# A change to a kernel

A Trainium2 kernel in raw Bass. Each change is traced through the code before it is run; then its result is given, and at the end why.

## The inputs

From the reference program:

~~~python
kernel_name = 'mk_perceiver_d1_seqx_r4_9c2898'
~~~

The reference program's inputs, by name, type and shape:

~~~text
x: float32 [16, 64, 1024]
ctx_4096: float32 [16, 1024, 1024]
L0_xattn_x1_scale: float32 [1]
L0_xattn_x1_zp: float32 [1]
L0_xattn_x2_scale: float32 [1]
L0_xattn_x2_zp: float32 [1]
L0_attn_Wqkv: float32 [1024, 1088]
L0_attn_Wo: float32 [1024, 1024]
L0_ffn_weight: float32 [1024, 1024]
L0_ffn_bias: float32 [1024]
L0_ffn_gate_w: float32 [8, 1024]
L0_ffn_in_channel_scale: float32 [8, 1024]
L0_ffn_out_channel_scale: float32 [8, 1024]
~~~

## The kernel

This version passes the check below. Parts that the changes do not touch are left out, as marked.

~~~python
from contextlib import ExitStack
import numpy as np
import concourse.bass as bass
from concourse import mybir
F32 = mybir.dt.float32
F16 = mybir.dt.float16
BF16 = mybir.dt.bfloat16
U8 = mybir.dt.uint8
FP8 = mybir.dt.float8e4
I16 = mybir.dt.int16
I32 = mybir.dt.int32
ALU = mybir.AluOpType
ACT = mybir.ActivationFunctionType
AX = mybir.AxisListType
P = 128
B, S, H = 16, 64, 1024
TILES = B * S // P
NH, D = 32, 32
NQKV = NH * D + 2 * D
KT = H // P
E = 8
HALF = 512
# ... lines 23 to 33 left out
def bias_factors():
    base = 2.0 ** (-2.0 ** (-(np.log2(NH) - 3)))
    slopes = (base ** np.arange(1, NH + 1, dtype=np.float64)).astype(np.float32)
    slopes = slopes.reshape(2, 2, 2, 2, 2).transpose(2, 0, 3, 1, 4).reshape(2, NH // 2)
    pos = np.arange(S, dtype=np.float32)
    d = pos[None, :] - pos[:, None]
    mask = np.where(d <= 0, np.float32(0), np.float32(NEG_INF)).astype(np.float32)
    return np.concatenate([np.repeat(slopes, S, axis=0), np.tile(d, (2, 1)), np.tile(mask, (2, 1))], axis=1)
class Step:
# ... lines 43 to 45 left out
    def is_step(self, *steps):
        return self.i in steps
# ... lines 48 to 67 left out
class Chain:
    def __init__(self, e, sem):
        self.e, self.sem, self.n = e, sem, 0
    def link(self, ins):
        ins.then_inc(self.sem, 1)
        self.n += 1
        self.e.wait_ge(self.sem, self.n)
# ... lines 75 to 86 left out
def build(nc, x, context, wqkv, wo, w_t, bias, quant_in, small_in, scales_in, out):
    ctx = ExitStack()
    with ctx:
        def sb(name, shape, dt):
            return ctx.enter_context(nc.sbuf_tensor(name, shape, dt))
        def sem(name):
            return ctx.enter_context(nc.semaphore(name))
        Wqkv = [sb(f"Wqkv_{p}", [P, KT, NQKV], F16) for p in ("hi", "lo")]
# ... lines 95 to 100 left out
        alibi_sb = sb("alibi_sb", [P, NH // 2 * S], F32)
        bias_sb = sb("bias_sb", [P, H], F32)
        small_sb = sb("small_sb", [P, 4 + KT * E + NH // 2 + 2 * S], F32)
        gate_sb = small_sb[:, 4:4 + KT * E].rearrange("p (k e) -> p k e", e=E)
        bias_parts = small_sb[:, 4 + KT * E:]
        slopes_sb, dist_sb, mask_sb = bias_parts[:, 0:NH // 2], bias_parts[:, NH // 2:NH // 2 + S], bias_parts[:, NH // 2 + S:]
        sign_sb, lower_sb, pair_sb = small_sb[0:4 * E, 0:1], small_sb[0:4 * E, 1:2], small_sb[:, 2:4]
# ... lines 108 to 110 left out
        ident_h = sb("ident_h", [P, P], F16)
        zfrac = sb("zfrac", [P, 3, S], BF16)
# ... lines 113 to 134 left out
        qT = [sb(f"qT_{p}", [P, 2, KT, S], F16) for p in ("hi", "lo")]
        kbd = [sb(f"kbd_{p}", [P, 2, 2 * S], F16) for p in ("hi", "lo")]
        vbd = [[sb(f"vbd{k}_{p}", [P, 2, 2 * D], F16) for p in ("hi", "lo")] for k in range(2)]
        Pr = sb("Pr", [P, 2, NH // 2 * S], F32)
        PT = [sb(f"PT_{p}", [P, 2, HALF], F16) for p in ("hi", "lo")]
# ... lines 140 to 151 left out
        C = ctx.enter_context(nc.psum_tensor("C", [P, 2, HALF], F32))
        T = ctx.enter_context(nc.psum_tensor("T", [P, 2, HALF], F32))
        R = ctx.enter_context(nc.psum_tensor("R", [P, 4, HALF], F32))
        s_quant = sem("s_quant")
        s_const = sem("s_const")
        s_alibi = sem("s_alibi")
# ... lines 158 to 167 left out
        s_whi = sem("s_whi")
# ... lines 169 to 212 left out
        s_is = sem("s_is")
        s_xs = sem("s_xs")
# ... lines 215 to 231 left out
        wt_v = w_t.rearrange("(k p) n -> p k n", p=P)
        def uses(t, c):
            return t * 2 + c // RING + (2 if t > 1 else 0)
        def weight_uses(kind):
            return uses(1, ITEMS - 1) + {"wo": 1, "ffn": 2}[kind]
        def weight_piece(k):
            return ring[:, k, :].rearrange("p (k n) -> p k n", k=2)
        def piece(t, h, b):
            return t * 4 + 2 * h + b
        def heads(h, b):
            return Pr[:, b, h * HALF:(h + 1) * HALF]
        def by_head(h, b):
            return heads(h, b).rearrange("p (g k) -> p g k", k=S)
        def of_heads(h, b):
            return mx[:, b, 8 * h:8 * h + 8]
        def to_heads(h, b):
            return of_heads(h, b).unsqueeze(2).broadcast_to([P, 8, S])
        def scores_to(t, h):
            return R[:, 2:4, :] if t < 2 and h == 1 else R[:, 0:2, :]
# ... lines 251 to 257 left out
        def project_to(m, n):
            return C[:, 1 - n, :] if m == 0 else R[:, n, :]
        def query_to(i, n):
            return C[:, 1 - n, :] if i == 1 else R[:, 2 + n, :]
        def ffn_to(t, n):
            return C[:, n, :] if t == TILES - 2 else R[:, 2 + n, :]
        last_sums = (R[:, 2, :], C[:, 0, 0:HALF // 2], C[:, 1, 0:HALF // 2])
        last_cols = (slice(0, HALF), slice(HALF, 3 * HALF // 2), slice(3 * HALF // 2, H))
        last_rows = (slice(0, 2), slice(2, 4), slice(4, KT))
        def last_scales(c):
            return R[:, 3, :] if c == 2 else T[:, Step(TILES).bank(f"is{c}"), 0:HALF // 2]
        block = ctx.enter_context(nc.Block())
        @block.sync
        def _(e):
            def load_piece(slot, use, dst, src):
                at_least(e, s_rf[slot], use)
                e.dma_start(dst, src).then_inc(s_ld[slot], 16)
            def load_context(t, first, count):
                for c in range(first, first + count):
                    pair, b = divmod(c, 2)
                    src = ctx_v[t * 2 + b:t * 2 + b + 1, :, 2 * pair:2 * pair + 2, :]
                    load_piece(c % RING, uses(t, c),
                               ring[:, c % RING, :].rearrange("p (k n) -> p k n", k=2),
                               src.rearrange("o p k n -> (o p) k n"))
            def turn_over(t):
                e.wait_ge(s_a, t + 1)
                at_least(e, s_ctx, t * 4)
                e.dma_start_transpose(out=aT[:, :, :], in_=a16[:, :]).then_inc(s_aT, 16)
            e.dma_start(quant[:, :], quant_in).then_inc(s_quant, 16)
            def loads(t):
                load_context(t, 0, 4)
                if t == 0:
                    e.dma_start(X[1][:, :], x_v[1]).then_inc(s_x[1], 16)
                load_context(t, 4, 2)
                if t == 1:
                    e.wait_ge(s_prep, 3)
                    e.dma_start(X[2][:, :], x_v[2]).then_inc(s_x[0], 16)
                if t == 3:
                    turn_over(t)
# ... lines 297 to 303 stand in the diff
            loads(0)
            for k in range(KT):
                e.dma_start(wqkv_raw[k], wqkv_v[:, k, :]).then_inc(s_lw[k], 16)
# ... lines 307 to 319 stand in the diff
            for t in range(3, TILES):
                loads(t)
            def store(t, cols):
                e.dma_start(out_v[t, :, cols], X[t % XBUFS][:, cols]).then_inc(s_out, 16)
            e.wait_ge(s_y, (TILES - 1) * 2)
            store(TILES - 2, slice(0, H))
            for n in range(2):
                e.wait_ge(s_y, (TILES - 1) * 2 + n + 1)
                store(TILES - 1, last_cols[n])
            e.wait_ge(s_end, 1)
            store(TILES - 1, last_cols[2])
            e.wait_ge(s_out, 16 * (TILES + 2))
        dq = 1.0 / (C_W * C_LN)
        @block.gpsimd
        def _(e):
            chain = Chain(e, s_pool)
            link = chain.link
            e.memset(rs[:, 3:4], 0.0).then_inc(s_warm, 1)
            e.memset(bfill[:, BRING * H // 2:], BASE_PAIR).then_inc(s_fill, 1)
            for m in (ident, ident_h):
                link(e.memset(m[:, :], 0.0))
                link(e.affine_select(out=m[:, :], in_=m[:, :], compare_op=ALU.not_equal,
                                     fill=1.0, base=0, pattern=[[-1, P]], channel_multiplier=1))
            for hi, lo in vbd:
                link(e.memset(hi[:, :, :], 0.0))
                link(e.memset(lo[:, :, :], 0.0))
            for k, value in enumerate((-0.5, EPS)):
                link(e.memset(consts[:, k:k + 1], value))
            e.nop().then_inc(s_init, 1)
            def inv_std(k, t):
                e.wait_ge(s_st[k], t + 1)
                link(e.tensor_tensor(rstd[k][:, 0:1], mv[k][:, 1:2], consts[:, 1:2], ALU.add))
                e.tensor_tensor(rstd[k][:, 1:2], rstd[k][:, 0:1], consts[:, 0:1], ALU.pow)\
                    .then_inc(s_rstd[k], 1)
            def with_row_sum(t):
                e.wait_ge(s_row, t + 1)
                x_t = X[t % XBUFS]
                e.tensor_tensor(x_t[:, :], x_t[:, :], rowsum[:, 1:2].broadcast_to([P, H]), ALU.add)\
                    .then_inc(s_xc, 1)
            def with_bias(m):
                if m == 0:
                    e.wait_ge(s_bias, 16)
                e.wait_ge(s_xl2, m + 1 + (m == TILES - 1))
                x_m = X[m % XBUFS]
                e.tensor_tensor(x_m[:, :], x_m[:, :], bias_sb[:, :], ALU.add).then_inc(s_x2b, 1)
            def total(t, n):
                cols, x_t = slice(n * HALF, (n + 1) * HALF), X[t % XBUFS]
                e.wait_ge(s_fe, t * 2 + n + 1)
                if n == 0:
                    e.wait_ge(s_x2b, t + 1)
                e.tensor_tensor(x_t[:, cols], x_t[:, cols], XL[:, cols], ALU.add).then_inc(s_y, 1)
# ... lines 371 to 384 stand in the diff
                inv_std(0, 1)
# ... lines 386 to 392 stand in the diff
                inv_std(0, 2)
                subtract_max(e, 0, 1, 0)
                subtract_max(e, 0, 1, 1)
                normalize(0, 0, 0)
                normalize(0, 0, 1)
# ... lines 398 to 404 stand in the diff
                normalize(1, 0, 1)
                subtract_max(e, 1, 1, 0)
                subtract_max(e, 1, 1, 1)
# ... lines 408 to 413 stand in the diff
                inv_std(1, 2)
                total(0, 0)
                total(0, 1)
            def opening(s):
                m = s.i - 1
                subtract_max(e, m, 1, 1)
                normalize(m, 1, 0)
                normalize(m, 1, 1)
                with_bias(s.i - 2)
                total(s.i - 2, 0)
                inv_std(1, s.i)
                if s.next:
                    inv_std(0, s.i + 1)
                total(s.i - 2, 1)
            def burst(s):
                if not s.is_step(2):
                    inv_std(2, s.i - 1)
                if s.next:
                    with_row_sum(s.i + 1)
# ... lines 433 to 435 left out
            def tail(s, last):
# ... lines 437 to 446 left out
                for n in range(2):
                    cols = last_cols[n]
                    e.wait_ge(s_fe, t * 2 + n + 1)
                    e.tensor_tensor(x_t[:, cols], x_t[:, cols], XL[:, cols], ALU.add).then_inc(s_y, 1)
            run_steps(entry, step_0, step_1, opening, burst, tail)
        @block.scalar
        def _(e):
            def hi_part(dst, src, scale, done):
                e.activation(dst, src, ACT.Identity, scale=scale).then_inc(done, 1)
            def load_x(t):
                if t < XBUFS:
                    e.wait_ge(s_prep, 3)
                else:
                    e.wait_ge(s_out, 16 * (t - XBUFS + 1))
                e.dma_start(X[t % XBUFS][:, :], x_v[t]).then_inc(s_x[t % 2], 16)
            def conv(t, c):
                slot, use = c % RING, uses(t, c)
                e.wait_ge(s_ld[slot], (use + 1) * 16)
                before = (t - 1) * 4 + 4 if c < 2 else (t - 1) * 4 + c // 2 + 1
                at_least(e, s_ctx, before if c < BRING else t * 4 + 1)
                e.activation(b8[:, c % BRING, :], ring[:, slot, :], ACT.Identity, scale=qR2,
                             bias=qZ2).then_inc(s_rf[slot], 1)
            def wqkv_hi(first, count):
                for k in range(first, first + count):
                    e.wait_ge(s_lw[k], 16)
                    e.activation(Wqkv[0][:, k, :], wqkv_raw[k], ACT.Identity, scale=C_W).then_inc(s_whi, 1)
            def wo_hi(k):
                e.wait_ge(s_ld[k], (weight_uses("wo") + 1) * 16)
                if k == 0:
                    e.wait_ge(s_wlo, KT)
                e.activation(Wo[0][:, 2 * k:2 * k + 2, :], weight_piece(k), ACT.Identity, scale=C_W)\
                    .then_inc(s_whi, 1)
            def sign(k):
                e.wait_ge(s_ld[k], (weight_uses("ffn") + 1) * 16)
                e.activation(sgn[:, 2 * k:2 * k + 2, :], weight_piece(k), ACT.Sign, scale=1.0,
                             saturate=False).then_inc(s_rf[k], 1)
            def exp(t, h, b):
                e.wait_ge(s_sub[b], t * 2 + h + 1)
                e.activation(heads(h, b), heads(h, b), ACT.Exp).then_inc(s_exp, 1)
            def outscale_copy(s):
# ... lines 487 to 491 left out
                e.activation(XL[:, :], R[:, 0:2, :].rearrange("p a n -> p (a n)"), ACT.Identity)\
# ... lines 493 to 503 left out
            def o_hi(s, h):
                m = s.i - 1
                e.wait_ge(s_pv, m * 4 + 2 * h + 2)
                at_least(e, s_wo, m * 2)
                e.activation(attT_half(0, h), T[:, s.bank(f"O{h}"), :]
                             .rearrange("p (b g t) -> p b g t", b=2, t=S),
                             ACT.Identity, scale=C_ATT).then_inc(s_ohi, 1)
# ... lines 511 to 516 left out
            def k_copy(s):
                e.wait_ge(s_kv, s.i + 1)
                at_least(e, s_Tk, s.i)
                e.activation(k_sb[:, :].rearrange("p (r d) -> p r d", r=4),
                             C[:, 0, 0:D].unsqueeze(1).broadcast_to([P, 4, D]), ACT.Identity,
                             scale=dq).then_inc(s_k, 1)
            def v_copy(s):
# ... lines 524 to 526 left out
                for b in range(2):
                    for h in range(2):
                        last = e.activation(hi[h * S:(h + 1) * S, b, h * D:(h + 1) * D],
                                            C[b * S:(b + 1) * S, 0, D:2 * D], ACT.Identity, scale=dq)
# ... lines 531 to 536 left out
            def q_hi(s, c):
                e.wait_ge(s_qT, s.i * 2 + c + 1)
                at_least(e, s_sc, s.i * 2)
                hi_part(qT[0][:, :, 4 * c:4 * c + 4, :].rearrange("p b g t -> p b (g t)"),
                        query_to(s.i, c).rearrange("p (b q) -> p b q", b=2), dq, s_qhi)
            def k_hi(s):
                e.wait_ge(s_Tk, s.i + 1)
                if s.is_step(0):
                    e.wait_ge(s_const, 16)
                at_least(e, s_sc, s.i * 2)
                for j in range(2):
                    last = e.activation(kbd[0][:, :, j * S:(j + 1) * S],
# ... lines 549 to 557 left out
            def router_exp(s):
                m = s.i - 1
                e.wait_ge(s_nmx, m + 1)
                e.activation(rt[:, E:2 * E], rl[:, 0:E], ACT.Exp, bias=rs[:, 0:1]).then_inc(s_rexp, 1)
            def rt_copy(s):
                m = s.i - 1
                e.wait_ge(s_rT, m + 1)
                at_least(e, s_os, m)
                hi_part(rT[:, :], T[0:4 * E, s.bank("rT"), :].bitcast(F16)[:, 0:P], 1.0,
                        s_free[s.bank("rT")])
            def xs_hi(s, c):
                m = s.i - 1
                e.wait_ge(s_xs, m * 2 + c + 1)
                if c == 0:
# ... lines 572 to 577 stand in the diff
            e.wait_ge(s_prep, 1)
            def entry():
                conv(0, 0)
                conv(0, 1)
                conv(0, 2)
                t0_copy(Step(-1))
                conv(0, 3)
                conv(0, 4)
                conv(0, 5)
            def step_0(s):
                conv(0, 6)
                wqkv_hi(0, 2)
                t0_copy(s)
                wqkv_hi(2, 2)
                t1_hi(s, 0)
                t1_hi(s, 1)
                wqkv_hi(4, 4)
                for c in range(3):
                    conv(1, c)
                k_copy(s)
                q_hi(s, 0)
                k_hi(s)
                q_hi(s, 1)
                v_copy(s)
                conv(1, 4)
# ... lines 603 to 647 stand in the diff
                t2_copy(s, 0)
                t2_copy(s, 1)
                conv(2, 5)
                router_exp(s)
                conv(2, 6)
                rt_copy(s)
                conv(2, 7)
                xs_hi(s, 0)
                xs_hi(s, 1)
                conv(3, 0)
                outscale_copy(ahead)
# ... lines 659 to 664 stand in the diff
                    load_x(s.i + 1)
                conv(s.i, 7)
                exp(m, 1, 0)
                pt_hi(s, 0, 0)
                pt_hi(s, 0, 1)
                exp(m, 1, 1)
                o_hi(s, 0)
                outscale_copy(s)
                if s.next:
                    conv(s.i + 1, 0)
                    conv(s.i + 1, 1)
                pt_hi(s, 1, 0)
                pt_hi(s, 1, 1)
                if s.next:
                    conv(s.i + 1, 2)
                o_hi(s, 1)
                t1_hi(s, 0)
                t1_hi(s, 1)
                if s.next:
                    conv(s.i + 1, 3)
                store(s)
            def burst(s):
                if s.next and not s.is_step(2):
                    conv(s.i + 1, 4)
                k_copy(s)
                v_copy(s)
# ... lines 691 to 715 stand in the diff
                t = TILES - 1
                exp(t, 1, 0)
                pt_hi(s, 0, 0)
                pt_hi(s, 0, 1)
                exp(t, 1, 1)
                outscale_copy(s)
                o_hi(s, 0)
                pt_hi(s, 1, 0)
                pt_hi(s, 1, 1)
                o_hi(s, 1)
                t2_copy(s, 0)
                t2_copy(s, 1)
                router_exp(s)
                rt_copy(s)
# ... lines 730 to 736 left out
        def _(e):
            chain = Chain(e, s_dve)
            link = chain.link
            def lo_part(dst, src, hi, scale, done):
                if scale == 1.0:
                    e.tensor_tensor(dst, src, hi, ALU.subtract).then_inc(done, 1)
                else:
                    e.scalar_tensor_tensor(dst, src, scale, hi, ALU.mult, ALU.subtract)\
# ... lines 745 to 747 left out
            link(e.reciprocal(qR2, qS2))
            link(e.tensor_scalar(qZ2s, qZ2, BASE, None, ALU.add))
            e.tensor_tensor(qS12, qS1, qS2, ALU.mult).then_inc(s_prep, 1)
            e.wait_ge(s_prep, 1)
            link(e.reciprocal(qR1, qS1))
            link(e.tensor_scalar(zi32[:, :], qZ1, 0.0, 255.0, ALU.max, ALU.min))
            link(e.tensor_copy(qZi, zi32[:, :]))
            link(e.tensor_tensor(qF, qZi, qZ1, ALU.subtract))
            link(e.tensor_scalar(zflag[:, :], qF, 0.0, None, ALU.not_equal))
            link(e.scalar_tensor_tensor(qC, qZ2s, -1.0, qS12, ALU.mult, ALU.mult))
            link(e.tensor_scalar(qKf, qF, float(H), None, ALU.mult))
            link(e.tensor_copy(zfrac[:, 0, :], qF.broadcast_to([P, S])))
            link(e.tensor_tensor(qT1, qF, zfrac[:, 0, 0:1], ALU.subtract))
            link(e.tensor_copy(zfrac[:, 1, :], qT1.broadcast_to([P, S])))
            link(e.tensor_tensor(qT2, qT1, zfrac[:, 1, 0:1], ALU.subtract))
            e.tensor_copy(zfrac[:, 2, :], qT2.broadcast_to([P, S])).then_inc(s_prep, 1)
            e.wait_ge(s_prep, 2)
            def wqkv_lo(first, count):
                for k in range(first, first + count):
                    e.wait_ge(s_whi, k + 1)
                    lo_part(Wqkv[1][:, k, :], wqkv_raw[k], Wqkv[0][:, k, :], C_W, s_wlo)
            def wo_lo(k):
# ... lines 770 to 775 stand in the diff
                    e.wait_ge(s_scales, 32)
                part, raw = scales[:, k, :], scales_raw[k]
                link(e.tensor_copy(part, raw))
                link(e.tensor_scalar(part, part, sign_sb, None, ALU.mult))
                last = e.scalar_tensor_tensor(part, raw, lower_sb, part, ALU.mult, ALU.add)
                if k == 0:
                    link(last)
                else:
                    last.then_inc(s_prep, 1)
            def conv(t, c):
                e.wait_ge(s_ld[c % RING], (uses(t, c) + 1) * 16)
                e.wait_ge(s_ctx, t * 4 + 1 if c >= BRING else (t - 1) * 4 + c // 2 + 1)
                e.tensor_scalar(b8[:, c % BRING, :], ring[:, c % RING, :], qR2, qZ2, ALU.mult, ALU.add)\
                    .then_inc(s_rf[c % RING], 1)
            def half_stats(k, src, h):
                link(e.bn_stats(st[k][:, h, :], src[:, h * HALF:(h + 1) * HALF]))
# ... lines 792 to 796 left out
            def norm(k, t, dst, src, ins_done):
                e.wait_ge(s_rstd[k], t + 1)
                ins = e.tensor_scalar(dst[:, :], src[:, :], mv[k][:, 0:1], rstd[k][:, 1:2],
                                      ALU.subtract, ALU.mult)
                ins_done(ins)
            def norm0_rows(t):
                at_least(e, s_T1, {0: 0, 1: 0, 2: 2}.get(t, 2 * t))
                e.wait_ge(s_rstd[0], t + 1)
                link(e.tensor_scalar(tok[:, :], x_in(t)[:, :], mv[0][:, 0:1], rstd[0][:, 1:2],
                                     ALU.subtract, ALU.mult))
                at_least(e, s_T0, min(t, 2))
                at_least(e, s_aT, 16 * (t - 2))
                link(e.tensor_scalar(aq, tok[:, :], qR1, qZ1, ALU.mult, ALU.add))
            def norm0_quant(t):
                link(e.tensor_scalar(aq, aq, 0.0, 255.0, ALU.max, ALU.min))
                at_least(e, s_xc, t)
                e.tensor_scalar(a16[:, :], aq, qZi, None, ALU.subtract, ALU.add,
                                accum_out=rowsum[:, 0:1]).then_inc(s_a, 1)
                e.wait_ge(s_a, t + 1)
                e.tensor_scalar(rowsum[:, 1:2], rowsum[:, 0:1], qKf, qC, ALU.add, ALU.mult)\
                    .then_inc(s_row, 1)
# ... lines 818 to 822 left out
            def x1(s):
# ... lines 824 to 826 left out
                e.scalar_tensor_tensor(src[:, :], C[:, :, :].rearrange("p a n -> p (a n)"), qS12,
                                       src[:, :], ALU.mult, ALU.add).then_inc(s_x1, 1)
# ... lines 829 to 839 left out
            def v_lo(s):
                e.wait_ge(s_vhi, s.i + 1)
                hi, lo = vbd[s.i % 2]
                for b in range(2):
                    for h in range(2):
                        at = (slice(h * S, (h + 1) * S), b, slice(h * D, (h + 1) * D))
                        last = e.scalar_tensor_tensor(lo[at], C[b * S:(b + 1) * S, 0, D:2 * D],
                                                      1.0 / (C_W * C_LN), hi[at],
                                                      ALU.mult, ALU.subtract)
# ... lines 849 to 853 left out
            def k_lo(s):
                bank = s.bank("Tk")
                e.wait_ge(s_khi, s.i + 1)
                for j in range(2):
                    at = (slice(None), slice(None), slice(j * S, (j + 1) * S))
                    last = e.scalar_tensor_tensor(kbd[1][at], T[:, bank, 0:P]
                                                  .rearrange("p (b k) -> p b k", b=2),
                                                  pair_sb[:, j:j + 1], kbd[0][at],
                                                  ALU.mult, ALU.subtract)
                last.then_inc(s_free[bank], 1)
            def scores_in(t, h, b):
                e.wait_ge(s_sc, t * 2 + h + 1)
                if piece(t, h, b) == 0:
                    e.wait_ge(s_alibi, 1)
                at_least(e, s_PT, piece(t - 1, h, b) + 1)
                rows, bias_rows = (r.rearrange("p (r c) -> p r c", r=2)
                                   for r in (heads(h, b), alibi_sb[:, h * HALF:(h + 1) * HALF]))
                e.scalar_tensor_tensor(rows, scores_to(t, h)[:, :, b * 256:(b + 1) * 256], SCALE, bias_rows,
                                       ALU.mult, ALU.add).then_inc(s_stt, 1)
# ... lines 873 to 875 left out
            def row_sum(t, h, b):
                e.wait_ge(s_exp, piece(t, h, b) + 1)
                link(e.tensor_reduce(of_heads(h, b), by_head(h, b), AX.X, ALU.add))
                e.reciprocal(of_heads(h, b), of_heads(h, b)).then_inc(s_rcp, 1)
# ... lines 880 to 883 left out
            def o_lo(s, h):
                bank = s.bank(f"O{h}")
                e.wait_ge(s_ohi, (s.i - 1) * 2 + h + 1)
                for b in range(2):
                    last = e.scalar_tensor_tensor(
                        attT_half(1, h)[:, b, :, :],
                        T[:, bank, b * 256:(b + 1) * 256].rearrange("p (g t) -> p g t", t=S),
                        C_ATT, attT_half(0, h)[:, b, :, :], ALU.mult, ALU.subtract)
                last.then_inc(s_free[bank], 1)
            def x2(s, n):
                m = s.i - 1
                x_m = X[m % XBUFS]
                e.wait_ge(s_wo, m * 2 + n + 1)
                cols = slice(n * HALF, (n + 1) * HALF)
                e.scalar_tensor_tensor(x_m[:, cols], project_to(m, n), 1.0 / (C_W * C_ATT), x_m[:, cols],
                                       ALU.mult, ALU.add).then_inc(s_x2, 1)
                e.wait_ge(s_x2, m * 2 + n + 1)
                if n == 0:
                    half_stats(2, x_m, 0)
                else:
                    stats(2, x_m, (1,))
            def last_norm2(m):
                e.wait_ge(s_T1, TILES * 2)
                e.wait_ge(s_rstd[2], m + 1)
                for n in range(2):
                    cols = slice(n * HALF, (n + 1) * HALF)
                    e.tensor_scalar(tok[:, cols], X[m % XBUFS][:, cols], mv[2][:, 0:1],
                                    rstd[2][:, 1:2], ALU.subtract, ALU.mult).then_inc(s_xl2, 1)
# ... lines 912 to 921 left out
            def router_probs(s):
                m = s.i - 1
                e.wait_ge(s_rexp, m + 1)
                link(e.tensor_reduce(rs[:, 1:2], rt[:, E:2 * E], AX.X, ALU.add))
                link(e.reciprocal(rs[:, 2:3], rs[:, 1:2]))
                link(e.tensor_scalar(rt[:, 2 * E:3 * E], rt[:, E:2 * E], rs[:, 2:3], None, ALU.mult))
                at_least(e, s_rT, m)
                r2 = rt[:, 2 * E:3 * E].unsqueeze(1).broadcast_to([P, 2, E])
                link(e.tensor_copy(rstack[:, 0:2, :], r2))
                e.tensor_tensor(rstack[:, 2:4, :], r2, rstack[:, 0:2, :], ALU.subtract)\
                    .then_inc(s_rst, 1)
            def xs(s, c):
# ... lines 934 to 936 left out
                e.scalar_tensor_tensor(rows, T[:, bank, :], C_XS, rows, ALU.mult, ALU.mult)\
# ... lines 938 to 942 left out
            def result(s, n):
                t = s.i - 2
                cols = slice(n * HALF, (n + 1) * HALF)
                e.wait_ge(s_ose, t + 1)
                e.wait_ge(s_ffn, t * 2 + n + 1)
                e.scalar_tensor_tensor(XL[:, cols], ffn_to(t, n), 1.0 / C_XS, XL[:, cols],
                                       ALU.mult, ALU.mult).then_inc(s_fe, 1)
            def last_xs(c):
                e.wait_ge(s_is, (TILES - 1) * 2 + c + 1)
                rows = ln2T[:, last_rows[c], :].rearrange("p k t -> p (k t)")
                e.scalar_tensor_tensor(rows, last_scales(c), C_XS, rows, ALU.mult, ALU.mult)                    .then_inc(s_xs, 1)
# ... lines 954 to 957 left out
            def last_result(n):
                cols = last_cols[n]
                e.wait_ge(s_ose, TILES)
                e.wait_ge(s_ffn, (TILES - 1) * 2 + n + 1)
                e.scalar_tensor_tensor(XL[:, cols], last_sums[n], 1.0 / C_XS, XL[:, cols],
                                       ALU.mult, ALU.mult).then_inc(s_fe, 1)
            def softmax_in(t, h):
                scores_in(t, h, 0)
                scores_in(t, h, 1)
                row_max(t, h, 0)
                if t > 1:
                    subtract_max(e, t, h, 0)
                row_max(t, h, 1)
            def entry():
# ... lines 972 to 977 stand in the diff
                scales_by_part(0)
                conv(0, 7)
                scales_by_part(1)
            def step_0(s):
                x1(s)
                norm1(s)
                wqkv_lo(0, 1)
                t1_lo(s, 0)
                t1_lo(s, 1)
                wqkv_lo(1, 7)
                conv(1, 3)
                q_lo(s, 0)
                k_lo(s)
                q_lo(s, 1)
                v_lo(s)
                softmax_in(0, 0)
            def step_1(s, ahead):
                stats0(2)
                softmax_in(0, 1)
                row_sum(0, 0, 0)
                row_sum(0, 0, 1)
                norm0_rows(2)
                x1(s)
                pt_lo(s, 0, 0)
# ... lines 1002 to 1016 stand in the diff
                q_lo(s, 0)
                wo_lo(3)
# ... lines 1019 to 1033 stand in the diff
                norm2(s)
                o_lo(ahead, 1)
                stats0(3)
                router_max(s)
                router_probs(s)
                xs(s, 0)
                xs(s, 1)
                xs_lo(s, 0)
                xs_lo(s, 1)
                x2(ahead, 0)
                x2(ahead, 1)
                x1(ahead)
                norm1(ahead)
                result(ahead, 0)
# ... lines 1048 to 1050 left out
            def opening(s):
                m = s.i - 1
                row_sum(m, 1, 0)
                pt_lo(s, 0, 0)
                pt_lo(s, 0, 1)
                row_sum(m, 1, 1)
# ... lines 1057 to 1068 left out
                x2(s, 0)
                x2(s, 1)
            def burst(s):
# ... lines 1072 to 1074 left out
                if s.next:
                    norm0_rows(s.i + 1)
                    norm0_quant(s.i + 1)
# ... lines 1078 to 1090 left out
                row_sum(s.i, 0, 0)
                row_sum(s.i, 0, 1)
                softmax_in(s.i, 1)
            def tail(s, last):
                t = TILES - 1
                row_sum(t, 1, 0)
                pt_lo(s, 0, 0)
                pt_lo(s, 0, 1)
                row_sum(t, 1, 1)
# ... lines 1100 to 1104 left out
                x2(s, 0)
                x2(s, 1)
# ... lines 1107 to 1121 left out
                e.tensor_tensor(x_t[:, cols], x_t[:, cols], XL[:, cols], ALU.add).then_inc(s_end, 1)
            run_steps(entry, step_0, step_1, opening, burst, tail)
        @block.tensor
        def _(e):
            e.wait_ge(s_init, 1)
            e.wait_ge(s_prep, 2)
            uneven = e.alloc_register("uneven")
            e.reg_load(uneven, zflag[0:1, 0:1])
            low, high = range(KT // 2), range(KT // 2, KT)
            def k_low(ks):
                return ks[0] == 0
            def bank_for(s, name):
                bank = s.bank(name)
                at_least(e, s_free[bank], s.turn(name))
                return bank
            def emptied(s, name):
                e.wait_ge(s_free[s.bank(name)], s.turn(name) + 1)
            def split_product(dst, lhs, rhs, first, last):
                e.matmul(dst, lhs[0], rhs[0], start=first, stop=False)
                e.matmul(dst, lhs[0], rhs[1], start=False, stop=False)
# ... lines 1142 to 1148 stand in the diff
                for k in range(KT):
                    at = slice(k * P, (k + 1) * P)
                    last = e.transpose(T[:, bank, :].bitcast(F16)[:, at], a16[:, at], ident_h[:, :])
                last.then_inc(s_T0, 1)
            def context(t, pair):
                if pair == 0:
                    if t < 2:
                        emptied(Step(t - 1), "T0")
                    else:
                        e.wait_ge(s_aT, 16 * (t - 1))
                    if t == 2:
                        e.wait_ge(s_x2, 2)
                    at_least(e, s_k, t)
                    at_least(e, s_v, t)
# ... lines 1163 to 1166 left out
                def products(k, lhs, first, last):
                    for n in range(2):
                        for b in range(2):
                            ins = e.matmul(C[b * S:(b + 1) * S, n, :], lhs(b),
                                           b16[:, (2 * pair + b) % BRING, k, n * HALF:(n + 1) * HALF],
                                           start=first, stop=last)
                    return ins
                def rows(k):
                    return lambda b: aT[:, 2 * pair + k, b * S:(b + 1) * S]
# ... lines 1176 to 1190 left out
            def kv(s, ks=range(KT)):
# ... lines 1192 to 1195 left out
                for k in ks:
                    if s.is_step(0):
                        e.wait_ge(s_wlo, k + 1)
                    last = split_product(C[:, 0, 0:2 * D], [t[:, k, :] for t in T16],
                                         [w[:, k, H:NQKV] for w in Wqkv], k == 0, k == KT - 1)
                if ks[-1] == KT - 1:
                    last.then_inc(s_kv, 1)
            def query(s, n, ks=range(KT)):
                if k_low(ks):
                    if s.is_step(1) and n == 1:
# ... lines 1206 to 1209 left out
                for k in ks:
                    rows = [t[:, k, :].rearrange("p (b t) -> p b t", b=2) for t in T16]
                    for g in range(4):
                        dst = query_to(s.i, n).rearrange("p (b g t) -> p g b t", b=2, t=S)[:, g]
                        at = (4 * n + g) * P
                        hi, lo = (w[:, k, at:at + P] for w in Wqkv)
# ... lines 1216 to 1258 left out
            def project(s, n, ks):
# ... lines 1260 to 1270 left out
                for k in ks:
                    if m == 0 and n == 0:
                        e.wait_ge(s_rf[k // 2], weight_uses("wo") + 1)
                    last = split_product(project_to(m, n), [t[:, k, :] for t in attT],
                                         [w[:, k, n * HALF:(n + 1) * HALF] for w in Wo],
# ... lines 1276 to 1298 left out
            def router_t(s):
                bank = bank_for(s, "rT")
                e.wait_ge(s_rst, s.i)
                e.transpose(T[0:4 * E, bank, :].bitcast(F16)[:, 0:P],
                            rstack[:, :, :].rearrange("p a e -> p (a e)"), ident_h[:, :])\
                    .then_inc(s_rT, 1)
            def inscale(s, c):
                bank = bank_for(s, f"is{c}")
                if c == 0:
                    emptied(s, "rT")
                    if s.is_step(1):
# ... lines 1310 to 1315 left out
            def outscale(s, n):
                if s.i <= TILES:
                    emptied(Step(s.i - 1), f"is{n}")
                if s.is_step(2):
# ... lines 1320 to 1324 left out
                ins = e.matmul(R[:, n, :], rT[:, :], outsc[:, n * HALF:(n + 1) * HALF],
# ... lines 1326 to 1328 left out
            def ffn(s, n, ks):
                if s.is_step(2) and n == 0 and k_low(ks):
# ... lines 1331 to 1335 left out
                for k in ks:
                    for part in range(2):
                        last = e.matmul(ffn_to(s.i - 2, n), XS[part][:, k, :],
                                        sgn[:, k, n * HALF:(n + 1) * HALF],
# ... lines 1340 to 1356 left out
                    e.wait_ge(s_fe, (TILES - 2) * 2 + n)
                for c in chunks:
                    e.wait_ge(s_xslo, c + 1)
                    for k in range(last_rows[c].start, last_rows[c].stop):
                        for part in range(2):
                            last = e.matmul(last_sums[n], XS[part][:, k, :], sgn[:, k, cols],
                                            start=k == 0 and part == 0, stop=k == KT - 1 and part == 1)
                if k == KT - 1:
                    last.then_inc(s_ffn, 1)
            def entry():
                t0(Step(-1))
                context(0, 0)
                context(0, 1)
            def step_0(s):
# ... lines 1371 to 1379 stand in the diff
                    if k < KT - 2:
                        query(s, 1, [k])
                tk(s)
                query(s, 1, range(KT - 2, KT))
                scores(s, 0)
                scores(s, 1)
                context(1, 0)
                context(1, 1)
            def step_1(s, ahead):
                context(1, 2)
# ... lines 1390 to 1398 stand in the diff
                query(s, 0, low[2:])
                tk(s)
                query(s, 0, high[:2])
                pt(s, 1, 0)
                pt(s, 1, 1)
                query(s, 0, high[2:])
                query(s, 1, low)
                pv(s, 1)
                scores(s, 0)
                query(s, 1, high)
                project(s, 0, low)
                scores(s, 1)
                project(s, 1, low)
                pt(ahead, 0, 0)
# ... lines 1413 to 1432 left out
                ffn(ahead, 0, low)
                outscale(ahead, 0)
                outscale(ahead, 1)
                ffn(ahead, 0, high)
                ffn(ahead, 1, low)
                t1(ahead)
                ffn(ahead, 1, high)
            def opening(s):
                context(s.i, 2)
                ffn(s, 0, low)
                pt(s, 0, 0)
                pt(s, 0, 1)
                ffn(s, 0, high)
# ... lines 1446 to 1449 left out
                ffn(s, 1, low)
# ... lines 1451 to 1455 left out
                ffn(s, 1, high)
# ... lines 1457 to 1459 left out
            def burst(s):
# ... lines 1461 to 1479 left out
                else:
                    ffn(Step(TILES), 0, low[:2])
                scores(s, 1)
            def tail(s, last):
                ffn(s, 0, low[2:])
                pt(s, 0, 0)
                ffn(s, 0, high[:1])
                pt(s, 0, 1)
                ffn(s, 0, high[1:])
                outscale(s, 0)
                outscale(s, 1)
                ffn(s, 1, low[:1])
                pv(s, 0)
                ffn(s, 1, low[1:])
                project(s, 0, low)
                pt(s, 1, 0)
                pt(s, 1, 1)
                project(s, 1, low)
                pv(s, 1)
                ffn(s, 1, high[:2])
# ... lines 1500 to 1516 stand in the diff
                    last_ffn(n, [1, 2])
            run_steps(entry, step_0, step_1, opening, burst, tail)
_INS = ["x", "ctx_4096", "L0_attn_Wqkv", "L0_attn_Wo", "L0_ffn_weight", "L0_ffn_bias"]
_SCALARS = ["L0_xattn_x1_scale", "L0_xattn_x1_zp", "L0_xattn_x2_scale", "L0_xattn_x2_zp"]
def small_table(gate_w):
    t = np.zeros((P, 4), np.float32)
    rows = np.arange(P)
    lower = rows[:4 * E] // E % 2
    t[:4 * E, 0] = 1 - 2 * lower
    t[:4 * E, 1] = lower
    t[:, 2] = rows // D % 2 == 0
    t[:, 3] = rows // D % 2 == 1
    gate = gate_w.T.reshape(KT, P, E).transpose(1, 0, 2).reshape(P, KT * E)
    return np.concatenate([t, gate, bias_factors()], axis=1).astype(np.float32)
def kernel(**inputs):
# ... lines 1532 to 1537 left out
    arrays["small_in"] = small_table(np.asarray(inputs["L0_ffn_gate_w"]))
# ... lines 1539 to 1544 left out
    out = nc.dram_tensor("out", (B, S, H), F32, kind="ExternalOutput").ap()
# ... lines 1546 to 1548 left out
~~~

## The check

Each version is built for the chip and then run in the instruction-level simulator with its race detector on. The run must end, and the outputs must be finite and agree with the reference within bounds. A version can fail by a data race, a semaphore race, a deadlock, NaN or inf, wrong values, a read of memory that it has not written, or a refusal by the build. The simulator fills memory that was never written with NaN and refuses most reads of bytes that still belong to an earlier tile.

## Change 1, to the kernel above

~~~diff
--- before.py
+++ after.py
@@ -297,7 +297,6 @@
                 if t == 0:
                     for k in range(2):
                         e.dma_start(scales_raw[k], scales_in[:, k, :]).then_inc(s_scales, 16)
-                    e.dma_start(small_sb[:, :], small_in).then_inc(s_const, 16)
                 load_context(t, 6, 2)
                 if t > 3:
                     turn_over(t)
@@ -307,13 +306,10 @@
             loads(1)
             for k in range(KT // 2):
                 load_piece(k, weight_uses("wo"), weight_piece(k), wo_v[:, 2 * k:2 * k + 2, :])
+            for k in range(KT // 2):
+                load_piece(k, weight_uses("ffn"), weight_piece(k), wt_v[:, 2 * k:2 * k + 2, :])
+            load_context(2, 0, 2)
             turn_over(2)
-            def load_signs(first, count):
-                for k in range(first, first + count):
-                    load_piece(k, weight_uses("ffn"), weight_piece(k), wt_v[:, 2 * k:2 * k + 2, :])
-            load_signs(0, 3)
-            load_context(2, 0, 2)
-            load_signs(3, 1)
             e.dma_start(bias_sb[:, :], bias.rearrange("(o n) -> o n", o=1).broadcast_to([P, H]))\
                 .then_inc(s_bias, 16)
             load_context(2, 2, ITEMS - 2)
@@ -371,14 +367,6 @@
             def normalize(t, h, b):
                 e.wait_ge(s_rcp, piece(t, h, b) + 1)
                 e.tensor_tensor(by_head(h, b), by_head(h, b), to_heads(h, b), ALU.mult).then_inc(s_nrm, 1)
-            def attention_bias():
-                e.wait_ge(s_const, 16)
-                table = alibi_sb[:, :].rearrange("p (g k) -> p g k", k=S)
-                heads_by_keys = [P, NH // 2, S]
-                link(e.tensor_tensor(table, slopes_sb.unsqueeze(2).broadcast_to(heads_by_keys),
-                                     dist_sb.unsqueeze(1).broadcast_to(heads_by_keys), ALU.mult))
-                e.tensor_tensor(table, table, mask_sb.unsqueeze(1).broadcast_to(heads_by_keys), ALU.add)\
-                    .then_inc(s_alibi, 1)
             def entry():
                 inv_std(0, 0)
                 with_row_sum(0)
@@ -386,7 +374,6 @@
                 with_row_sum(1)
             def step_0(s):
                 inv_std(1, 0)
-                attention_bias()
                 subtract_max(e, 0, 0, 0)
                 subtract_max(e, 0, 0, 1)
             def step_1(s, ahead):
@@ -398,7 +385,6 @@
                 inv_std(1, 1)
                 normalize(0, 1, 0)
                 normalize(0, 1, 1)
-                with_row_sum(2)
                 subtract_max(e, 1, 0, 0)
                 subtract_max(e, 1, 0, 1)
                 normalize(1, 0, 0)
@@ -408,6 +394,7 @@
                 normalize(1, 1, 0)
                 normalize(1, 1, 1)
                 inv_std(2, 0)
+                with_row_sum(2)
                 with_bias(0)
                 inv_std(0, 3)
                 inv_std(2, 1)
@@ -572,6 +559,7 @@
                     at_least(e, s_ffn, m * 2)
                 hi_part(XS[0][:, 4 * c:4 * c + 4, :], ln2T[:, 4 * c:4 * c + 4, :], 1.0, s_xshi)
             e.dma_start(X[0][:, :], x_v[0]).then_inc(s_x[0], 16)
+            e.dma_start(small_sb[:, :], small_in).then_inc(s_const, 16)
             e.wait_ge(s_warm, 1)
             e.wait_ge(s_fill, 2)
             e.activation(rs[:, 2:3], rs[:, 3:4], ACT.Identity)
@@ -603,45 +591,45 @@
                 conv(1, 5)
             def step_1(s, ahead):
                 exp(0, 0, 0)
+                conv(1, 6)
                 exp(0, 0, 1)
-                conv(1, 6)
+                conv(1, 7)
                 exp(0, 1, 0)
-                conv(1, 7)
-                exp(0, 1, 1)
                 pt_hi(s, 0, 0)
                 pt_hi(s, 0, 1)
+                exp(0, 1, 1)
                 wo_hi(0)
                 t1_hi(s, 0)
                 t1_hi(s, 1)
                 wo_hi(1)
                 k_copy(s)
                 v_copy(s)
+                o_hi(s, 0)
                 wo_hi(2)
-                o_hi(s, 0)
                 k_hi(s)
                 wo_hi(3)
                 pt_hi(s, 1, 0)
                 pt_hi(s, 1, 1)
-                load_x(3)
                 sign(0)
                 q_hi(s, 0)
+                o_hi(s, 1)
                 sign(1)
-                o_hi(s, 1)
+                q_hi(s, 1)
+                load_x(3)
                 sign(2)
-                q_hi(s, 1)
                 exp(1, 0, 0)
                 exp(1, 0, 1)
                 sign(3)
-                conv(2, 0)
                 pt_hi(ahead, 0, 0)
                 pt_hi(ahead, 0, 1)
+                conv(2, 0)
                 exp(1, 1, 0)
                 exp(1, 1, 1)
+                o_hi(ahead, 0)
                 conv(2, 1)
-                o_hi(ahead, 0)
-                conv(2, 2)
                 pt_hi(ahead, 1, 0)
                 pt_hi(ahead, 1, 1)
+                conv(2, 2)
                 conv(2, 3)
                 o_hi(ahead, 1)
                 conv(2, 4)
@@ -659,6 +647,7 @@
                 conv(3, 1)
                 t1_hi(ahead, 0)
                 t1_hi(ahead, 1)
+                conv(3, 2)
             def opening(s):
                 m = s.i - 1
                 if s.next:
@@ -691,25 +680,23 @@
                 k_hi(s)
                 if s.is_step(2):
                     store(s)
-                    conv(s.i + 1, 2)
+                    conv(s.i + 1, 3)
                 elif s.next:
                     conv(s.i + 1, 5)
                 t2_copy(s, 0)
                 t2_copy(s, 1)
                 q_hi(s, 0)
                 if s.is_step(2):
-                    conv(s.i + 1, 3)
+                    conv(s.i + 1, 4)
                 router_exp(s)
+                rt_copy(s)
                 if s.is_step(2):
-                    conv(s.i + 1, 4)
-                rt_copy(s)
+                    conv(s.i + 1, 5)
                 exp(s.i, 0, 0)
                 xs_hi(s, 0)
                 xs_hi(s, 1)
                 q_hi(s, 1)
                 exp(s.i, 0, 1)
-                if s.is_step(2):
-                    conv(s.i + 1, 5)
                 if s.next:
                     conv(s.i + 1, 6)
             def tail(s, last):
@@ -770,6 +757,14 @@
                 e.wait_ge(s_whi, KT + k + 1)
                 hi, lo = (w[:, 2 * k:2 * k + 2, :] for w in Wo)
                 lo_part(lo, weight_piece(k), hi, C_W, s_rf[k])
+            def attention_bias():
+                e.wait_ge(s_const, 16)
+                table = alibi_sb[:, :].rearrange("p (g k) -> p g k", k=S)
+                heads_by_keys = [P, NH // 2, S]
+                link(e.tensor_tensor(table, slopes_sb.unsqueeze(2).broadcast_to(heads_by_keys),
+                                     dist_sb.unsqueeze(1).broadcast_to(heads_by_keys), ALU.mult))
+                e.tensor_tensor(table, table, mask_sb.unsqueeze(1).broadcast_to(heads_by_keys), ALU.add)\
+                    .then_inc(s_alibi, 1)
             def scales_by_part(k):
                 if k == 0:
                     e.wait_ge(s_const, 16)
@@ -972,6 +967,7 @@
                 stats0(0)
                 norm0_rows(0)
                 norm0_quant(0)
+                attention_bias()
                 stats0(1)
                 norm0_rows(1)
                 norm0_quant(1)
@@ -1002,15 +998,14 @@
                 norm1(s)
                 pt_lo(s, 0, 1)
                 row_sum(0, 1, 0)
-                row_sum(0, 1, 1)
                 t1_lo(s, 0)
                 t1_lo(s, 1)
-                norm0_quant(2)
+                row_sum(0, 1, 1)
                 wo_lo(0)
                 v_lo(s)
-                wo_lo(1)
                 o_lo(s, 0)
                 k_lo(s)
+                wo_lo(1)
                 wo_lo(2)
                 pt_lo(s, 1, 0)
                 pt_lo(s, 1, 1)
@@ -1019,15 +1014,16 @@
                 softmax_in(1, 0)
                 o_lo(s, 1)
                 q_lo(s, 1)
+                norm0_quant(2)
                 row_sum(1, 0, 0)
                 row_sum(1, 0, 1)
                 softmax_in(1, 1)
                 pt_lo(ahead, 0, 0)
                 pt_lo(ahead, 0, 1)
-                x2(s, 0)
                 row_sum(1, 1, 0)
                 row_sum(1, 1, 1)
                 o_lo(ahead, 0)
+                x2(s, 0)
                 x2(s, 1)
                 pt_lo(ahead, 1, 0)
                 pt_lo(ahead, 1, 1)
@@ -1142,7 +1138,7 @@
                 return e.matmul(dst, lhs[1], rhs[0], start=False, stop=last)
             def keep_clock(count):
                 for _ in range(count):
-                    e.matmul(R[:, 3, 0:P], ident_h[:, :], ident_h[:, :], start=True, stop=True)
+                    e.matmul(R[:, 3, :], ident_h[:, :], Wqkv[0][:, 0, 0:HALF], start=True, stop=True)
             def t0(s):
                 bank = bank_for(s, "T0")
                 e.wait_ge(s_a, s.i + 2)
@@ -1371,9 +1367,10 @@
                 context(0, 2)
                 t0(s)
                 context(0, 3)
-                keep_clock(40)
+                e.wait_ge(s_whi, 1)
+                keep_clock(9)
                 t1(s)
-                keep_clock(24)
+                keep_clock(4)
                 for k in range(KT):
                     kv(s, [k])
                     query(s, 0, [k])
@@ -1390,9 +1387,9 @@
                 context(1, 3)
                 pt(s, 0, 0)
                 pt(s, 0, 1)
-                keep_clock(24)
+                keep_clock(6)
                 t1(s)
-                keep_clock(14)
+                keep_clock(4)
                 kv(s)
                 query(s, 0, low[:2])
                 pv(s, 0)
@@ -1500,17 +1497,18 @@
                 project(s, 0, high)
                 project(s, 1, high)
                 ffn(s, 1, high[2:3])
-                keep_clock(56)
+                keep_clock(15)
                 t2(s)
                 router(s)
                 ffn(s, 1, high[3:])
-                keep_clock(22)
+                keep_clock(6)
                 router_t(s)
-                keep_clock(6)
+                keep_clock(2)
                 for c in range(3):
                     last_inscale(s, c)
                 outscale(last, 0)
                 outscale(last, 1)
+                keep_clock(3)
                 for n in range(3):
                     last_ffn(n, [0])
                 for n in range(3):
~~~

### Trace

1. Hunks in order.
- Sync `loads(0)`: the `small_sb` DMA (`s_const`) leaves this queue.
- Sync after the `wo` pieces: four `ffn` pieces, `load_context(2, 0, 2)`, then `turn_over(2)` (ring slots, `s_ld`, `s_rf`, `aT`, `a16`).
- Pool: `attention_bias` goes; `with_row_sum(2)` moves behind `inv_std(2, 0)` (`X[2]`, `s_xc`).
- Scalar: gains the `small_sb` DMA; `step_1` and `burst` are reordered; tile 3's conv calls shift by one.
- Vector: gains `attention_bias` (`alibi_sb`, `s_alibi`); `norm0_quant(2)`, `row_sum(0, 1, 1)`, `wo_lo(1)` and `x2(s, 0)` move.
- Tensor: `keep_clock` writes all of `R[:, 3, :]` from `Wqkv[0][:, 0, 0:HALF]`, with other counts, a new wait on `s_whi`, and a new call `keep_clock(3)` in `tail`.

2. `small_sb`. Does every reader still wait? `attention_bias`, `scales_by_part(0)` and Scalar's `k_hi` each have `e.wait_ge(s_const, 16)`; Vector's `k_lo` runs after Vector's own wait, and the reader of `gate_sb` is in left-out lines. There is still one DMA of +16, so 16 means that all of it landed. The DMA precedes every wait on Scalar's own queue, so no self-block arises.

3. `attention_bias` on Vector. The name `link` there is the `s_dve` chain. The product is linked, so the in-place add waits for it; the add increments `s_alibi`, and `scores_in(0, 0, 0)` waits for 1. Both operands are F32 views in SBUF. Pool's calls need nothing from it. Closed.

4. Ring. `uses(1, 7)` is 3, so `wo` is use 4, `ffn` is use 5, and tile 2 starts at use 6. Could the new sync order block?
- `load_piece(k, 5, ...)` needs `s_rf[k] >= 5`, supplied by `wo_lo(k)`. Vector runs 0, 1, 2, 3, and each needs only `wo_hi(k)`, whose loads are issued first.
- `load_context(2, 0, 2)` needs `s_rf[0]` and `s_rf[1]` at 6, from `sign(0)` and `sign(1)`, whose pieces are already queued.
- `turn_over(2)` needs `s_a >= 3`, from `norm0_quant(2)` after `q_lo(s, 1)`, and `s_ctx >= 8`, from tile 1. Neither needs a later sync load.
- `conv(2, 2)` follows on Scalar after `pt_hi(ahead, 1, 1)`. No cycle shows in the printed lines.

5. `norm0_quant(2)` later. It reads `aq`, which `norm0_rows(2)` wrote; the intervening printed calls name no write of `aq` or `a16`. Their allocations are left out, so possible aliases are not judged. `rowsum` is protected by `at_least(e, s_xc, 2)`, met by `with_row_sum(1)` in the entry. `with_row_sum(2)` now follows `inv_std(2, 0)`, which needs `x2(s, 1)`; Vector issues that before `x1(ahead)`. Closed.

6. Scalar `step_1`. Exponentials still run in piece order, so `s_exp` reaches 1, 2, 3, 4 as `row_sum` expects. `exp(0, 1, 1)` now waits behind two `pt_hi`, which need `normalize(0, 0, 0)` and `(0, 0, 1)`. Pool issues those after both `subtract_max(e, 0, 1, b)`, and Vector's `row_sum(0, 0, b)` needs only the first two exponentials. `conv(1, 6)` needs `s_ctx >= 5`, from `context(1, 0)` in Tensor's `step_0`. Closed. `load_x(3)` still precedes Vector's `stats0(3)`.

7. `x2(s, 0)` behind `o_lo(ahead, 0)`. Could Tensor need it before `pv(ahead, 0)`? `context(2, 0)` waits for `s_x2 >= 2`, but the second increment, `x2(s, 1)`, was already behind `o_lo(ahead, 0)`. Any separate wait for just 1 would be in left-out lines.

8. Tile 3 conversions. `conv(3, 2)` now ends `step_1`; `burst(2)` supplies 3, 4, 5 and 6, and the next opening supplies 7. Each item appears once. `conv(3, 2)` needs `s_ctx >= 10`, weaker than the 12 already required by `conv(3, 0)`. Closed.

9. `keep_clock` operands. Both are F16 with 128 contraction partitions; the output is 512 F32 columns, exactly one bank. The first read of `Wqkv[0][:, 0]` follows `e.wait_ge(s_whi, 1)`, incremented by `wqkv_hi(0, 2)`. That Scalar work follows `conv(0, 6)`, which needs `s_ctx` 1 only. No unwritten read and no cycle.

10. Widened bank 3 in the early steps. In `step_0`, `query_to(0, 1)` is `R[:, 3, :]`, written afterwards by the same engine. In `step_1`, bank 3 holds tile 0's second-half scores. Vector's `softmax_in(0, 1)` reads both column halves before `row_sum(0, 0, 0)`; `normalize(0, 0, 0)` waits for that through `s_rcp`, and Tensor's `pt(s, 0, 0)` transposes the normalized piece before `keep_clock(6)`. The order therefore covers columns 128 to 511 also.

11. Tail, with `t = 7`. `keep_clock(15)`, `keep_clock(6)` and `keep_clock(2)` all precede `last_inscale`. Tile 6's ffn uses `C`, and tile 7's projection uses `R[:, 0:2, :]`. The earlier tenant of bank 3, query 7, was consumed before `scores(7, 1)`. These calls do not destroy a live value.

12. The added `keep_clock(3)` comes after this:
`for c in range(3): last_inscale(s, c)`
`outscale(last, 0)` and `outscale(last, 1)`.
What does bank 3 hold there? `last_scales(2)` returns `R[:, 3, :]`. Vector's `last_xs(2)` waits for `s_is >= 7*2 + 2 + 1 = 17`, then reads `last_scales(2)` in a `scalar_tensor_tensor` into `ln2T`. The third input-scale product is therefore live in bank 3, and `keep_clock` overwrites all 512 columns with `start=True`.

13. Does something make Tensor wait until `last_xs(2)` has read? `keep_clock` itself contains no wait. `outscale(last, n)` has `if s.i <= TILES: emptied(...)`; `last` is the step beyond `TILES`, since its sums use tile 7, so that branch is skipped. Its other waits are partly left out, but its output is `R[:, n, :]` with `n` 0 or 1, not bank 3. The printed waits for this consumer's chain, `e.wait_ge(s_xslo, c + 1)`, stand in `last_ffn`, after `keep_clock(3)`. `last_ffn` for the third chunk would be ordered after the read; the dummy matmuls are not. The wait of `last_xs` orders it only after the product, not before the overwrite.

14. Consequence. Tensor can run straight from the third input scale through two short products into bank 3 while Vector works on `last_xs(0)` and `last_xs(1)` or reads bank 3. The Trainium skill's PSUM page says that a TensorE write and a VectorE read in the same bank and quadrant at once are a collision, with no arbitration, and that the guard must be a semaphore by bank and quadrant. Values could be ruined too, but the unordered write and read are met first by the race detector.

15. Weighing. The ring reorder, the bias move and the early widened writes close. The remaining fault is the added `keep_clock(3)` over `R[:, 3, :]` while `last_xs(2)` still has it to read. Only a left-out wait in `outscale` could order it. The forecast is a data race on PSUM bank 3 of `R` in the tail.

Verdict before the run: it fails with a data race (chance of passing: 10 in 100).

### Result

The version failed with a data race.

~~~text
PsumBankConflict: PSUM bank conflict (core 0): DVE READ(R) and the earlier PE WRITE(R) both use PSUM bank 7, partitions 0-31, and nothing orders them: the earlier instruction is PE instruction #3841 and engine DVE is only synchronized with PE instructions through #3836.
Prior Instruction I-7812 :  PE Matmult out=[dt.float32@R_set+1536:[[2048, 128], [1, 512]]] in=[dt.float16@Wqkv_hi_set:[[8704, 128], [1, 512]], dt.float16@ident_h_set:[[128, 128], [1, 128]]] start_tensor_calc=True stop_tensor_calc=True tile_size=(128, 128) tile_position=(0, 0) 
Current Instruction I-2548 : DVE TensorScalarPtr wait:S[s_is]>=17 out=[dt.float32@ln2T_set+512:[[1024, 128], [1, 512]]] in=[dt.float32@R_set+1536:[[2048, 128], [1, 512]], 16, dt.float32@ln2T_set+512:[[1024, 128], [1, 512]]] op0=AluOpType.mult reverse0=False op1=AluOpType.mult reverse1=False apply_transpose=False is_tensor_scalar_addr=False is_scalar_tensor_tensor=True is_tensor_tensor_scan=False negate_second_output=False  update:S[s_xs]++1
~~~

## Trying a fix

Step 12 found it: PE #3841 is likely the last of `keep_clock(3)`, writing `R` at 1536, bank 3; DVE's `s_is` >= 17 covers only #3836. The dummies need a bank with no pending reader. `R[:, 2, :]` serves without a wait: query 7 has left it, and `last_ffn(0, ...)` restarts it.

~~~diff
--- before.py
+++ after.py
@@ -1137,7 +1137,7 @@
                 e.matmul(dst, lhs[0], rhs[1], start=False, stop=False)
                 return e.matmul(dst, lhs[1], rhs[0], start=False, stop=last)
-            def keep_clock(count):
+            def keep_clock(count, bank=3):
                 for _ in range(count):
-                    e.matmul(R[:, 3, :], ident_h[:, :], Wqkv[0][:, 0, 0:HALF], start=True, stop=True)
+                    e.matmul(R[:, bank, :], ident_h[:, :], Wqkv[0][:, 0, 0:HALF], start=True, stop=True)
             def t0(s):
                 bank = bank_for(s, "T0")
@@ -1509,5 +1509,5 @@
                 outscale(last, 0)
                 outscale(last, 1)
-                keep_clock(3)
+                keep_clock(3, 2)
                 for n in range(3):
                     last_ffn(n, [0])
~~~

Bank 3 keeps the third input scale until `last_xs(2)` reads it. Bank 2 last held query 7, likely consumed before the scores of tile 7, and `last_sums[0]` begins there only later, on the same engine with `start=True`. No wait or semaphore count changes, so no new deadlock arises. The risks are a left-out reader of bank 2 and a second fault behind the first, perhaps in the ring or the final output; both look small. Chance of passing: 88 in 100.

The patched version passed the check.

The run confirms that with the late dummies in `R[:, 2, :]` no race is left in the simulator; the patched version was not run on a chip. The patch cures the fault, adds no order and gives up nothing of the change. That query 7 had left bank 2 rests on left-out lines, which the paragraph before the diff states flatly and the one after it as likely; the run reports nothing against it. The ring reorder and the bias move were not tested alone.

## Why change 1 failed

A filler matmul writes its bank like any other, so the bank's last reader must be ordered before it, by a wait if that reader is on another engine; `keep_clock` has no wait. The kernel before the change made its last call, `keep_clock(6)`, before `last_inscale`, where bank 3 held nothing still to be read.

A chip could be harmed. The code lets PE destroy the scales before VectorE reads them, and the Trainium skill's PSUM page says a TensorE write and a VectorE read on one bank and quadrant at once raise an unarbitrated `PSUM_COLLISION`. No chip run is shown.

The trace in hindsight. Steps 12 and 13 decided it: the live product in `R[:, 3, :]`, and `s_xslo` waits that come only in `last_ffn`, after the dummies. Step 4's use numbers and the `s_ctx` values in steps 6, 8 and 9 rest on `RING` and `BRING`, whose values are not printed. Step 13 left open a hidden wait in `outscale`; the message settles that none ordered this pair. The trace named no second fault, and the patched version keeps the ring reorder, the bias move and the early widened writes that it closed.

To carry over. When filler matmuls are added at a new point, list what the scratch bank holds there and find the wait that orders its last reader before the filler. A bank that was free at the earlier calls may be live at the new one.
